# A change to a kernel

A Trainium2 kernel in raw Bass. Each change is traced through the code before it is run; then its result is given, and at the end why.

## The inputs

From the reference program:

~~~python
kernel_name = 'mk_flamingo_gated_d1_seqx_r8_3669c9'
~~~

The reference program's inputs, by name, type and shape:

~~~text
x: float32 [32, 128, 128]
ctx_1024: float32 [32, 120, 128]
mask_SxS2_ik0: int32 [128, 120]
g_xattn: float32 [1]
g_ffn: float32 [1]
L0_xattn_Wq: float32 [128, 128]
L0_xattn_bq: float32 [128]
L0_xattn_Wk: float32 [128, 128]
L0_xattn_bk: float32 [128]
L0_xattn_Wv: float32 [128, 128]
L0_xattn_bv: float32 [128]
L0_xattn_Wo: float32 [128, 128]
L0_xattn_bo: float32 [128]
L0_ffn_gate_w: float32 [128, 8]
L0_ffn_gate_b: float32 [8]
L0_ffn_w1: float32 [8, 128, 512]
L0_ffn_b1: float32 [8, 512]
L0_ffn_w2: float32 [8, 512, 128]
L0_ffn_b2: float32 [8, 128]
~~~

## The kernel

This version passes the check below. Parts that the changes do not touch are left out, as marked.

~~~python
from contextlib import ExitStack
import concourse.bass as bass
from concourse import mybir
F32 = mybir.dt.float32
F32R = mybir.dt.float32r
I32 = mybir.dt.int32
U32 = mybir.dt.uint32
ALU = mybir.AluOpType
ACT = mybir.ActivationFunctionType
AX_X = mybir.AxisListType.X
B, LQ, D = 32, 128, 128
LK = 120
NH, DK = 16, 8
NE, FF = 8, 512
NC = FF // 128
GB = 4
NG = B // GB
HG = 4
NHG = NH // HG
NP = GB * NHG
TOK = GB * LQ
# ... lines 22 to 30 left out
SB = (6, 2)
NB = len(SB)
SB0 = [sum(SB[:b]) for b in range(NB)]
LAST = [SB0[b] + SB[b] for b in range(NB)]
TS = 256
TH = TS // 128
NTB = [(2 * n * TOK + NE * (TS - 1)) // TS for n in SB]
N0 = [sum(NTB[:b]) for b in range(NB + 1)]
NTM = max(NTB)
CAP = [n * TOK for n in SB]
NJ = max(CAP) // TS
ROWS = [NE * c + NE * TS for c in CAP]
W_B1 = FF + NC * D
W_B2 = W_B1 + NC
WROW = W_B2 + D
NW = 4
NZ = 6
# ... lines 48 to 57 stand in the diff
SUBS = [2 * TH * (n + 1) for n in NTB]
CA = NC // TH
PAIRS = 4
DRAIN_PAIRS = {32: 4, 33: 4, 34: 4, 35: 4, 36: 4, 37: 4}
NEVER = 10 ** 6
def round_plan():
    subs, pre, k = {}, {}, 0
    for b in range(NB):
        j, k = 0, max(k, GB * (LAST[b] + 1) + 5)
        if k < NR:
            pre[k - 1] = b
        while j < SUBS[b] and k < NR:
            n = 2 * DRAIN_PAIRS.get(k, PAIRS)
            subs[k] = [(b, i) for i in range(j, min(j + n, SUBS[b]))]
            j, k = j + n, k + 1
    return subs, pre
PLAN, PRE = round_plan()
ROUND_OF = {key: k for k, keys in PLAN.items() for key in keys}
PLANNED = [sum(1 for key in ROUND_OF if key[0] == b) for b in range(NB)]
FIRST_SUB = min(PLAN, default=B)
LAST_U = min(NHG * (FIRST_SUB - 1) + 1, NHG * B - 1)
STEPS = [(b, i) for b in range(NB) for i in [o[0] for o in OPENING] + list(range(SUBS[b] // 2))]
# ... lines 80 to 85 left out
def rows_out(i):
    return i - TH if i >= TH else None
ZT_THROUGH = [sum(1 for key in STEPS[:m + 1] if rows_in(*key)) for m in range(len(STEPS))]
YO_THROUGH = [sum(1 for key in STEPS[:m + 1] if rows_out(key[1]) is not None) for m in range(len(STEPS))]
STEP_OF_ROWS = {(b, q): m for m, (b, i) in enumerate(STEPS) for q in rows_in(b, i)}
def step_round(b, i):
    if i < 0:
        return min([k for k, c in PRE.items() if c == b], default=NEVER)
    return ROUND_OF.get((b, 2 * i + 1), NEVER)
LATE_STEP = min(m for m, key in enumerate(STEPS) if step_round(*key) >= LATE)
LATE_U = min(TH * N0[b] + i for b in range(NB) for i in range(TH * NTB[b]) if ROUND_OF.get((b, 2 * i), NEVER) >= LATE)
# ... lines 97 to 102 left out
def tile_of(n):
    b = max(b for b in range(NB) if N0[b] <= n)
    return b, n - N0[b]
def rows_of(q):
    b, i = tile_of(q // TH)
    return b, TH * i + q % TH
def in_u(n):
# ... lines 110 to 116 stand in the diff
    G, p = divmod(k, GB)
    found = []
    for one in EXTRAS[p]:
        F = G + one[1] if one else -1
        if one and (0 < F if one[0] in FIRST else 0 <= F) and F < NG:
# ... lines 122 to 133 left out
def wait(eng, sem, value):
    if value > 0:
        eng.wait_ge(sem, value)
def build(nc, x, ctx, mask, g_x, g_f, wq, bq, wk, bk, wv, bv, wo, bo, gate_w, gate_b, w1, b1, w2, b2,
          ident, sel, iota, hmask, out):
    with ExitStack() as es:
        def sb(name, shape, dt=F32):
            return es.enter_context(nc.sbuf_tensor(name, shape, dt))
        def ps(name):
# ... lines 143 to 150 stand in the diff
        ctx_sb = sb("ctx_sb", [LK, B, D])
        I = sb("I", [128, 128])
        I_r = sb("I_r", [128, 128], F32R)
# ... lines 154 to 159 stand in the diff
        one_f = sb("one_f", [128, 128])
        jt = sb("jt", [128, NJ])
        ones = sb("ones", [128, 128], F32R)
        ebase = sb("ebase", [128, NB, NE])
# ... lines 164 to 167 left out
        mask_i = sb("mask_i", [128, LK], I32)
# ... lines 169 to 179 left out
        wv_sb = sb("wv_sb", [128, D])
        bv_sb = sb("bv_sb", [128, 1])
        bvb = sb("bvb", [128, 128])
        wo_sb = sb("wo_sb", [128, D])
        bo_sb = sb("bo_sb", [128, D])
# ... lines 185 to 187 left out
        b2t = sb("b2t", [NE, D])
# ... lines 189 to 192 left out
        rstd1 = sb("rstd1", [128, 2, GB])
        stat2 = sb("stat2", [128, GB, 6])
# ... lines 195 to 201 stand in the diff
        Kb = sb("Kb", [128, 2, HG, KEYS])
        Kt = sb("Kt", [128, KEYS])
# ... lines 204 to 206 left out
        P = sb("P", [128, 4, HG, LK])
        PT = sb("PT", [LK, NPT, HG * LQ])
        orec = sb("orec", [128, LQ])
        OT = sb("OT", [128, TOK])
        xb = sb("xb", [128, GB, D])
# ... lines 212 to 215 left out
        idx = sb("idx", [128, GB, 8], U32)
        idxf = sb("idxf", [128, GB, 2])
# ... lines 218 to 221 left out
        pw = sb("pw", [128, NG, 2, GB])
        hot = sb("hot", [128, NG, 2, GB, NE])
        Mh = sb("Mh", [128, GB, NE], F32R)
        CU = sb("CU", [128, B + NB, NE], F32R)
# ... lines 226 to 237 stand in the diff
        tend = sb("tend", [128, NE, NE])
# ... lines 239 to 255 stand in the diff
        Eb = ps("E")
        Ob = ps("O")
# ... lines 258 to 265 left out
        zs_clear = [sem(f"zs_clear{b}") for b in range(NB)]
        out_done = sem("out_done")
        prep_dve = sem("prep_dve")
        prep_pool = sem("prep_pool")
# ... lines 270 to 289 left out
        rstd2_done = sem("rstd2_done")
        z2_done = sem("z2_done")
# ... lines 292 to 295 left out
        table_step = sem("table_step")
        tot_read = sem("tot_read")
        scat = [sem(f"scat{r}") for r in range(2)]
        w_in = [sem(f"w_in{r}") for r in range(NW)]
        z_in = [sem(f"z_in{r}") for r in range(NZ)]
        zt_done = sem("zt_done")
        u_ready = sem("u_ready")
# ... lines 303 to 309 stand in the diff
        N_FIRST = 16 * 8
        N_CONST = 16 * 10
        N_WPK = 16 * (NE + 3)
        X_PARTS = ((GB, 2 * GB), (2 * GB, B))
        C_PARTS = ((0, GB), (GB, 2 * GB), (2 * GB, B))
        def group_x(G):
            return X[:, G * GB:(G + 1) * GB, :]
        def batch_x(G, i):
            return X[:, G * GB + i, :]
        def bank(*key):
            return Sb[ENTRY[key]] if ENTRY[key] < NHG else Eb
        def ready(eng, *key):
            eng.wait_ge(e_ready, ENTRY[key] + 1)
        def freed(eng, *key):
            eng.wait_ge(e_free, ENTRY[key] + 1)
        def copied(eng, n):
            if n >= 0 and n % NHG:
                eng.wait_ge(pt_act, (NHG - 1) * (n // NHG) + n % NHG)
            elif n >= 0:
                eng.wait_ge(pt_dve, n // NHG + 1)
        def t_bank(n):
            return Ub if in_u(n) else Tb
        def u_bank(a):
# ... lines 333 to 342 stand in the diff
            sp.dma_start(I[:], ident).then_inc(in_first, 16)
            for dst, src in ((wk_sb[:], wk[:, :, 0:32]), (bk_raw[:], bk), (wq_sb[:], wq[:, :, 0:32]), (bq_raw[:], bq),
                             (hm[:], hmask), (wv_sb[:], wv)):
                sp.dma_start(dst, src).then_inc(in_first, 16)
            b0, b1_ = C_PARTS[0]
            sp.dma_start(ctx_sb[:, b0:b1_, :], ctx[b0:b1_].rearrange("b k d -> k b d")).then_inc(in_ctx[0], 16)
            sp.dma_start(mask_i[:], mask).then_inc(in_const, 16)
            for dst, src in ((gx, g_x), (gf, g_f), (bo_sb, bo), (bg_sb, gate_b), (iota_sb, iota)):
                sp.dma_start(dst[:], src.partition_broadcast(128)).then_inc(in_const, 16)
            for dst, src in ((wo_sb[:], wo), (bv_sb[:], bv), (wg_sb[:], gate_w), (b2_sb[:], b2)):
                sp.dma_start(dst, src).then_inc(in_const, 16)
            for r, (b0, b1_) in enumerate(X_PARTS):
# ... lines 355 to 364 stand in the diff
                        sp.dma_start(wpk[e, :, FF:W_B1].rearrange("p (c d) -> p c d", c=NC),
                                     w2[e].rearrange("(c p) d -> p c d", p=128)).then_inc(wpk_done, 16)
                    sp.dma_start(wpk[:, :, W_B1:W_B2].rearrange("e p c -> p e c"),
                                 b1.rearrange("p (e c) -> p e c", e=NE)).then_inc(wpk_done, 16)
                    sp.wait_ge(b2t_done, 1)
                    sp.dma_start(b2d, b2t[:]).then_inc(b2d_done, 16)
                    sp.wait_ge(b2d_done, 16)
                    sp.dma_start(wpk[:, :, W_B2:WROW].rearrange("e p d -> p e d"),
                                 b2d.partition_broadcast(128)).then_inc(wpk_done, 16)
# ... lines 374 to 380 stand in the diff
            def load_z(n):
                b, i = tile_of(n)
                if i == 0:
                    for q in range(2):
                        sp.wait_ge(scat[q], 16 * 2 * GB * ((LAST[b] + 1 - q) // 2))
                if n >= NZ:
                    c, j = tile_of(n - NZ)
                    sp.wait_ge(zt_done, ZT_THROUGH[STEP_OF_ROWS[c, TH * j + TH - 1]])
# ... lines 389 to 420 stand in the diff
            def entry(*key):
                if ENTRY[key] >= len(FIRST):
                    pe.wait_ge(e_free, ENTRY[key])
                return bank(*key)
            def z_entry(G):
                a = entry("Z", G)
                pe.wait_ge(z1_done, G + 1)
                for i in range(GB):
                    last = nc.tensor.transpose(a[:, i * LQ:(i + 1) * LQ], z1[:, i, :], I[:])
                last.then_inc(e_ready, 1)
            def c_entry(G):
                a = entry("C", G)
                pe.wait_ge(in_ctx[min(G, 2)], 16)
                for i in range(GB):
                    last = nc.tensor.transpose(a[:, i * LK:(i + 1) * LK], ctx_sb[:, G * GB + i, :], I[0:LK, 0:LK])
                last.then_inc(e_ready, 1)
# ... lines 437 to 444 left out
            def v_entry(G):
                a = entry("V", G)
                freed(pe, "C", G)
                for i in range(GB):
                    last = mm(a[0:LK, i * D:(i + 1) * D], cT[:, i * LK:(i + 1) * LK], wv_sb[:], start=True, stop=True)
                last.then_inc(e_ready, 1)
# ... lines 451 to 467 left out
            def transposes(n):
                pe.wait_ge(s_free, n + 1)
                copied(pe, prior_t(n))
                for j in range(HG):
                    last = nc.tensor.transpose(t_bank(n)[0:LK, j * LQ:(j + 1) * LQ], P[:, n % 4, j, :], I[:])
                last.then_inc(t_ready, 1)
            begun = {"batches": 0, "step": None}
            def steps_read():
                if begun["step"] is not None:
                    wait(pe, yo_done, YO_THROUGH[begun["step"]])
                    wait(pe, zt_done, ZT_THROUGH[begun["step"]])
            def values(k):
# ... lines 480 to 486 left out
                for g in range(NHG):
                    for j in range(HG):
                        mm(Ob[32 * j:32 * j + 32, 0:LQ], Vm[:, G % 2, i * HG + j, 32 * g:32 * g + 32],
                           PT[:, (NHG * k + g) % NPT, j * LQ:(j + 1) * LQ],
                           start=(g == 0), stop=(g == NHG - 1), tile_position=(0, 32 * j))
            def sums(k):
                steps_read()
                begun["batches"] = k + 1
                for g in range(NHG):
                    for j in range(HG):
                        last = mm(Ob[32 * j:32 * j + 32, LQ:2 * LQ], oneV[:, g, :],
                                  PT[:, (NHG * k + g) % NPT, j * LQ:(j + 1) * LQ],
                                  start=(g == 0), stop=(g == NHG - 1), tile_position=(0, 32 * j))
                last.then_inc(pv_done, 1)
            def proj_entry(G):
                a = entry("PROJ", G)
                pe.wait_ge(o_free, at(G, GB, GB) + 1)
                for i in range(GB):
                    last = mm(a[:, i * D:(i + 1) * D], OT[:, i * LQ:(i + 1) * LQ], wo_sb[:], start=True, stop=True)
                last.then_inc(e_ready, 1)
            def z2_entry(F):
# ... lines 508 to 514 stand in the diff
                freed(pe, "Z2", F)
                for i in range(GB):
                    last = mm(a[:, i * NE:(i + 1) * NE], z2T[:, i * LQ:(i + 1) * LQ], wg_sb[:], start=True, stop=True)
                last.then_inc(e_ready, 1)
            def rank_entry(F):
                a, c0 = entry("RANK", F), F * GB + sb_of(F)
                pe.wait_ge(route_step, at(F, ROUTE, R_COUNT))
                mm(a[:, 0:GB * NE], tri[:], Mh[:].rearrange("p i e -> p (i e)"), start=True, stop=False)
                last = mm(a[:, 0:GB * NE], ones[:], CU[:, c0:c0 + GB, :].rearrange("p i e -> p (i e)"), start=False,
                          stop=True)
                if F + 1 in LAST:
                    last = mm(a[:, GB * NE:(GB + 1) * NE], ones[:], CU[:, c0 + GB, :], start=True, stop=True)
                last.then_inc(e_ready, 1)
            entries = {"Z": z_entry, "C": c_entry, "K": k_entry, "Q": q_entry, "V": v_entry, "PROJ": proj_entry,
                       "Z2": z2_entry, "GATE": gate_entry, "RANK": rank_entry}
            def first_product(b, i):
                n, a = N0[b] + i // TH, TH * N0[b] + i
                pe.wait_ge(w_in[n % NW], 16 * (n // NW + 1))
                pe.wait_ge(zt_done, ZT_THROUGH[STEP_OF_ROWS[b, TH * (i // TH) + TH - 1]])
                before = prior(a, late_u)
                if before is not None:
# ... lines 536 to 540 left out
                for c in range(CA):
                    h = i % TH * CA + c
                    last = mm(u_bank(a)[:, c * TS:(c + 1) * TS], wbuf[:, n % NW, h * 128:(h + 1) * 128],
                              zT[:, n % 2, :], start=True, stop=True)
                last.then_inc(u_ready, 1)
            def y_step(b, i):
# ... lines 547 to 549 left out
                if before is not None:
                    wait(pe, yo_done, YO_THROUGH[before])
                    wait(pe, zt_done, ZT_THROUGH[before])
                if m == LATE_STEP:
                    pe.wait_ge(s_free, NHG * B)
# ... lines 555 to 557 left out
                q = rows_out(i)
                if q is not None:
                    n, h = N0[b] + q // TH, q % TH
                    pe.wait_ge(h_done, NC * (n + 1))
                    for c in range(NC):
                        last = mm(y[:, 2 * 128:3 * 128], H[:, n % 2, c, h * 128:(h + 1) * 128],
                                  wbuf[:, n % NW, FF + c * D:FF + (c + 1) * D], start=(c == 0), stop=(c == NC - 1))
                for q in rows_in(b, i):
# ... lines 566 to 572 stand in the diff
                    i, q = divmod(j, 2)
                    if q == 1:
                        y_step(b, i)
                    elif i < TH * NTB[b]:
                        first_product(b, i)
            def round_(k):
                ks = PLAN.get(k, [])
                old, new = 0 <= k - 1 < B, k + 1 < B
                first, middle, last = entries_of(k)
# ... lines 582 to 588 left out
                for g in range(NHG - 1):
# ... lines 590 to 592 left out
                    if k < B:
# ... lines 594 to 613 left out
            nc.tensor.transpose(Tb[0:NE, 0:D], b2_sb[:], I[:]).then_inc(b2p_ready, 1)
            pe.wait_ge(prep_dve, 13)
            mm(Ob[:, 0:D], bvb[:], wo_sb[:], start=True, stop=True).then_inc(bvo_ready, 1)
# ... lines 617 to 630 left out
        def _(act):
            def exps(n):
                act.wait_ge(max_done, n + 1)
                wait(act, t_ready, n - 3)
# ... lines 635 to 639 left out
            def copy_pt(n):
                act.wait_ge(t_ready, n + 1)
                wait(act, pv_done, n // NHG - 1)
                nc.scalar.copy(PT[:, n % NPT, :], t_bank(n)[0:LK, :]).then_inc(pt_act, 1)
            def evict(name, G):
# ... lines 645 to 652 left out
                elif name == "K":
                    ready(act, *key)
                    wait(act, kb_done, G)
# ... lines 656 to 662 left out
            def hidden(b, i):
                n, a = N0[b] + i // TH, TH * N0[b] + i
                act.wait_ge(u_ready, a + 1)
                if n >= 2:
                    c, j = tile_of(n - 2)
                    act.wait_ge(y_ready, STEP[c, TH * (j + 1) + TH - 1] + 1)
                for c in range(CA):
                    h = i % TH * CA + c
                    nc.scalar.activation(H[:, n % 2, h, :], u_bank(a)[:, c * TS:(c + 1) * TS], ACT.Relu,
                                         bias=wbuf[:, n % NW, W_B1 + h:W_B1 + h + 1]).then_inc(h_done, 1)
# ... lines 673 to 677 left out
            def round_(k):
                ks = PLAN.get(k, [])
                G, p = divmod(k, GB)
                first, _, last = entries_of(k)
# ... lines 682 to 712 left out
            nc.scalar.copy(b2t[:], Tb[0:NE, 0:D]).then_inc(b2t_done, 1)
# ... lines 714 to 719 left out
        def _(pool):
            def rstd(mv, r, done, G):
                nc.gpsimd.tensor_tensor(r[:, 0, :], mv[:, :, 1], eps4[:], ALU.add).then_inc(done, 1)
                pool.wait_ge(done, at(G, 2, 1))
                nc.gpsimd.tensor_tensor(r[:, 1, :], r[:, 0, :], mhalf4[:], ALU.pow).then_inc(done, 1)
            def normalise(dst, G, mv, r, done, r_done):
                pool.wait_ge(r_done, at(G, 2, 2))
                for i in range(GB):
                    ins = nc.gpsimd.tensor_scalar(dst[:, i, :], batch_x(G, i), mv[:, i, 0:1], r[:, 1, i:i + 1],
                                                  ALU.subtract, ALU.mult)
                ins.then_inc(done, 1)
            def masked_keys(G):
# ... lines 732 to 734 left out
                for j in range(HG):
                    ins = nc.gpsimd.tensor_scalar(Kb[:, G % 2, j, :], Kt[:], hm[:, j:j + 1], None, ALU.mult)
                ins.then_inc(kb_done, 1)
            def residual_base(G):
                if G >= 1:
                    freed(pool, "PROJ", G - 1)
                nc.gpsimd.tensor_tensor(xb[:], group_x(G), bo_sb[:].unsqueeze(1).broadcast_to((128, GB, D)),
                                        ALU.add).then_inc(xb_done, 1)
            def scatter(F, part, parts):
                if part == 0:
                    b = sb_of(F)
                    if F in SB0:
                        pool.wait_ge(zs_clear[b], 16)
                    pool.wait_ge(z2_done, F + 1)
                    pool.wait_ge(route_step, at(F, ROUTE, R_POS))
                for i in range(GB):
                    for k in range(2):
                        if (2 * i + k) * parts // (2 * GB) != part:
                            continue
# ... lines 754 to 771 stand in the diff
                if 0 <= G + F < NG and G + F + 1 not in LAST:
                    for part in parts:
                        scatter(G + F, part, GB)
                if p == 2 and 0 <= G - 1 < NG:
                    pool.wait_ge(ln2_step, at(G - 1, 2, 2))
# ... lines 777 to 783 stand in the diff
                if p == 2 and G + 1 < NG:
                    masked_keys(G + 1)
                if p == 3 and G + 2 < NG:
                    pool.wait_ge(ln1_step, at(G + 2, 2, 2))
                    rstd(mv1, rstd1, rstd1_done, G + 2)
                    ready(pool, "Z", G + 1)
# ... lines 790 to 802 stand in the diff
                nc.gpsimd.memset(oneV[:, g, DK * g:DK * g + DK], 1.0)
            nc.gpsimd.memset(Vm[:], 0.0).then_inc(const_done, 1)
            pool.wait_ge(const_done, 2)
            for G in range(2):
                pool.wait_ge(ln1_step, at(G, 2, 2))
                rstd(mv1, rstd1, rstd1_done, G)
                if G == 0:
                    normalise(z1, 0, mv1, rstd1, z1_done, rstd1_done)
                    masked_keys(0)
                else:
                    ready(pool, "Z", 0)
                    normalise(z1, 1, mv1, rstd1, z1_done, rstd1_done)
            pool.wait_ge(prep_dve, 16)
# ... lines 816 to 823 stand in the diff
            def apart():
                v.memset(spare[0:1, :], 0.0)
            def stats(stat, mv, G, step):
                for i in range(GB):
                    ins = v.bn_stats(stat[:, i, :], batch_x(G, i))
# ... lines 829 to 842 left out
            def row_max(n):
# ... lines 844 to 846 left out
                v.tensor_reduce(nmax[:, n % 4, :], Sb[n % NHG][:, 0:HG * LK].rearrange("p (j k) -> p j k", j=HG),
                                AX_X, ALU.max, negate=True).then_inc(max_done, 1)
            def copy_pt(n):
                dve.wait_ge(t_ready, n + 1)
                wait(dve, pv_done, n // NHG - 1)
                v.tensor_copy(PT[:, n % NPT, :], t_bank(n)[0:LK, :]).then_inc(pt_dve, 1)
            def unload(k):
                dve.wait_ge(pv_done, k + 1)
                G, i = divmod(k, GB)
                v.reciprocal(orec[:], Ob[:, LQ:2 * LQ]).then_inc(orec_done, 1)
# ... lines 857 to 859 left out
                v.tensor_tensor(OT[:, i * LQ:(i + 1) * LQ], Ob[:, 0:LQ], orec[:], ALU.mult).then_inc(o_free, 1)
            def residual(G):
                ready(dve, "PROJ", G)
                dve.wait_ge(xb_done, G + 1)
                v.tensor_tensor(group_x(G), bank("PROJ", G)[:].rearrange("p (i d) -> p i d", i=GB), xb[:],
                                ALU.add).then_inc(e_free, 1)
            def route(F, part):
                count = [(0, 0, ROUTE_1, R_COUNT, R_COUNT, R_POS)[part]]
                def then(ins, needed=True):
                    count[0] += 1
                    ins.then_inc(route_step, 1)
                    if needed:
                        dve.wait_ge(route_step, at(F, ROUTE, count[0]))
                if part == 0:
                    ready(dve, "GATE", F)
                    v.tensor_tensor(gs[:], bank("GATE", F)[:, 0:GB * NE].rearrange("p (i e) -> p i e", i=GB),
                                    bg_sb[:].unsqueeze(1).broadcast_to((128, GB, NE)),
                                    ALU.add).then_inc(e_free, 1)
                elif part == 1:
# ... lines 879 to 889 left out
                    assert count[0] == ROUTE_1
                elif part == 2:
                    dve.wait_ge(route_step, at(F, ROUTE, ROUTE_1))
                    c0 = F * GB + sb_of(F)
                    for k in range(2):
                        ins = v.tensor_tensor(hot[:, F, k, :, :], iota_sb[:].unsqueeze(1).broadcast_to((128, GB, NE)),
                                              idxf[:, :, k].unsqueeze(2).broadcast_to((128, GB, NE)), ALU.is_equal)
                    then(ins)
                    then(v.tensor_tensor(Mh[:], hot[:, F, 0, :, :], hot[:, F, 1, :, :], ALU.add))
                    for i in range(GB):
                        then(v.tensor_tensor(CU[:, c0 + i + 1, :], CU[:, c0 + i, :].bitcast(F32),
                                             Mh[:, i, :].bitcast(F32), ALU.add))
                    assert count[0] == R_COUNT
                elif part == 3:
                    ready(dve, "RANK", F)
                    ins = v.tensor_tensor(pe8[:], bank("RANK", F)[:, 0:GB * NE].rearrange("p (i e) -> p i e", i=GB),
                                          ebase[:, sb_of(F), :].unsqueeze(1).broadcast_to((128, GB, NE)), ALU.add)
                    if F + 1 in LAST:
                        ins = v.tensor_copy(tot[:], bank("RANK", F)[:, GB * NE:(GB + 1) * NE])
                    ins.then_inc(e_free, 1)
                elif part == 4:
# ... lines 911 to 916 stand in the diff
                    dve.wait_ge(ediff_done, F + 1)
                    then(v.tensor_scalar(esum[:], ediff[:], 1.0, None, ALU.add))
                    then(v.reciprocal(prec[:], esum[:]))
                    then(v.tensor_scalar(pw[:, F, 0, :], prec[:], tf[:, 0:1], None, ALU.mult))
                    then(v.tensor_tensor(pw[:, F, 1, :], pw[:, F, 0, :], ediff[:], ALU.mult), False)
# ... lines 922 to 928 stand in the diff
                    if needed:
                        dve.wait_ge(table_step, NTAB * b + count[0])
                if part == 0:
                    freed(dve, "RANK", SB0[b] + BG - 1)
                    v.tensor_tensor(tcmp[:], jt[:].unsqueeze(1).broadcast_to((128, NE, NJ)),
                                    tot[:].unsqueeze(2).broadcast_to((128, NE, NJ)),
                                    ALU.is_lt).then_inc(tot_read, 1)
                    dve.wait_ge(tot_read, b + 1)
                    then(v.tensor_reduce(nt8[:], tcmp[:], AX_X, ALU.add))
                    then(v.tensor_tensor(tend[:], upto[:], nt8[:].unsqueeze(1).broadcast_to((128, NE, NE)), ALU.mult))
                    then(v.tensor_reduce(end8[:], tend[:], AX_X, ALU.add))
                    assert count[0] == 3
                elif part == 1:
                    then(v.tensor_tensor(icmp[:, 0:NT, :], end8[:].unsqueeze(1).broadcast_to((128, NT, NE)),
# ... lines 943 to 967 stand in the diff
                y = y_bank(m)
                dve.wait_ge(y_ready, m + 1)
# ... lines 970 to 975 stand in the diff
                    elif len(rows) == 2:
                        ins = v.tensor_copy(zT[:], y[:, 2 * 128:4 * 128].rearrange("p (h q) -> p h q", h=2))
                    else:
                        ins = v.tensor_copy(zT[:, n % 2, h * 128:(h + 1) * 128], y[:, 3 * 128:4 * 128])
                    ins.then_inc(zt_done, 1)
# ... lines 981 to 988 stand in the diff
                    i, q = divmod(j, 2)
                    if q == 1:
                        y_step(b, i)
# ... lines 992 to 1001 stand in the diff
                G, p = divmod(k, GB)
                first, middle, _ = entries_of(k)
                if k < B:
# ... lines 1005 to 1008 left out
                if 0 <= k - 1 < B:
                    unload(k - 1)
                step(ks[1:2])
                if k < B:
# ... lines 1013 to 1015 left out
                if p < 3 and 0 <= G - 2 < NG:
                    route(G - 2, {0: 2, 1: 4, 2: 5}[p])
                if p == 1 and G - 2 == NG - 1:
                    route(G - 2, 5)
                step(ks[3:4])
                if p == 1 and G - 1 in LAST:
                    table(sb_of(G - 2), 0)
                    if G >= NG:
                        table(sb_of(G - 2), 1)
                step(ks[5:6])
# ... lines 1026 to 1038 stand in the diff
                if p == 1 and 0 <= G - 1 < NG:
                    freed(dve, "PROJ", G - 1)
                    apart()
                    stats(stat2, mv2, G - 1, ln2_step)
                if p == 2 and G + 2 < NG:
# ... lines 1044 to 1046 left out
                if p == 3 and 0 <= G - 1 < NG:
# ... lines 1048 to 1057 left out
            isq = 1.0 / float(DK) ** 0.5
            stats(stat1, mv1, 0, ln1_step)
            made(v.tensor_scalar(wq_sb[:], wq_sb[:], isq, None, ALU.mult), False)
            for g in range(NHG):
                r = slice(32 * g, 32 * g + 32)
                v.tensor_scalar(bqn[r, :], bq_raw[r, g:g + 1], isq, None, ALU.mult)
                ins = v.tensor_copy(bkn[r, :], bk_raw[r, g:g + 1])
            made(ins)
            made(v.tensor_copy(I_r[:], I[:]), False)
            dve.wait_ge(in_const, N_CONST)
            made(v.tensor_scalar(mbias[:], mask_i[:], 0.0, MASKED, ALU.is_equal, ALU.mult))
            made(v.tensor_reduce(mtmp[:, 0:1], mbias[:], AX_X, ALU.max))
            made(v.tensor_scalar(mtmp[:, 1:2], mtmp[:, 0:1], 0.0, None, ALU.is_equal))
            made(v.reciprocal(mtmp[:, 2:3], mtmp[:, 1:2]))
            made(v.tensor_tensor(mtmp[:, 3:4], mtmp[:, 1:2], mtmp[:, 2:3], ALU.mult), False)
            made(v.tensor_copy(mb_r[:], mbias[:]), False)
# ... lines 1074 to 1081 stand in the diff
            made(v.tensor_scalar(tri[:], tri_i[:], 0.0, None, ALU.is_gt), False)
            for b in range(NB):
                v.tensor_scalar(ebase[:, b, :], it[:, 0:NE], float(CAP[b]), float(TS), ALU.mult, ALU.add)
            v.tensor_scalar(jt[:], it[:, 0:NJ], float(TS), None, ALU.mult)
            made(v.tensor_tensor(upto[:], it[:, 0:NE].unsqueeze(1).broadcast_to((128, NE, NE)),
                                 it[:, 0:NE].unsqueeze(2).broadcast_to((128, NE, NE)), ALU.is_le))
# ... lines 1088 to 1090 left out
            v.scalar_tensor_tensor(bo_sb[:], Ob[:, 0:D], mtmp[:, 3:4], bo_sb[:], ALU.mult, ALU.add).then_inc(o_free, 1)
# ... lines 1092 to 1096 left out
            for b in range(NB):
                if PLANNED[b] == 0:
                    for i, _ in OPENING:
# ... lines 1100 to 1109 stand in the diff
           L0_ffn_b1, L0_ffn_w2, L0_ffn_b2):
    import numpy as np
    import concourse.bacc as bacc
    from concourse.bass_utils import run_bass_kernel_spmd
    r = np.arange(128)
    rows = np.stack([(4 * (r // 8 % 4) + g) * DK + r % DK for g in range(NHG)])
    def stacked(w):
        return np.ascontiguousarray(np.transpose(np.asarray(w)[rows], (2, 0, 1)))
    def stacked_bias(b):
        return np.ascontiguousarray(np.asarray(b)[rows].T)
# ... lines 1120 to 1125 left out
    arrays = {
# ... lines 1127 to 1129 left out
        "wv": c(a(L0_xattn_Wv).T), "bv": c(a(L0_xattn_bv).reshape(D, 1)),
# ... lines 1131 to 1144 left out
    res = run_bass_kernel_spmd(nc, [named], core_ids=[0])
    return res.results[0]["out_0"]
~~~

## The check

Each version is built for the chip and then run in the instruction-level simulator with its race detector on. The run must end, and the outputs must be finite and agree with the reference within bounds. A version can fail by a data race, a semaphore race, a deadlock, NaN or inf, wrong values, a read of memory that it has not written, or a refusal by the build. The simulator fills memory that was never written with NaN and refuses most reads of bytes that still belong to an earlier tile.

## Change 1, to the kernel above

~~~diff
--- before.py
+++ after.py
@@ -48,10 +48,16 @@
 ROUTE_1, ROUTE = 4, 17
 R_COUNT = 10
 R_POS = 13
-NTAB, TAB_AT = 17, 11
-NYG = 16
+NTAB = 10
+ZW, Z_TOK, Z_EXP = D + 4, D, D + 1
+NYO = 6
+NDP = NYO + 4
+TRASH = 2 + NDP * TS
+UB = GB // 2
+NU = B // UB
+NYG = 6
 NPT = 8
-ZROW = 8 * D
+ZROW = 8 * ZW
 NIT = 48
 LEAD = TH + 1
 OPENING = ((-2, (0, 1)), (-1, (2,))) if TH == 2 else ((-1, (0, 1)),)
@@ -110,7 +116,10 @@
     return n % 2 == 1 and n <= LAST_U
 def prior_t(n):
     return max([m for m in range(max(n - 3, 0), n) if in_u(m) == in_u(n)], default=-1)
-NGATHER = 2 * B
+RESULTS_AT = 3
+COMBINE_FROM = 22
+def combined_by(j):
+    return min(sum(2 if m % 2 else 1 for m in range(COMBINE_FROM, j)), 2 * GB * SB0[-1])
 def sb_of(F):
     return max(b for b in range(NB) if SB0[b] <= F)
 def entries_of(k):
@@ -143,8 +152,8 @@
             return es.enter_context(nc.psum_tensor(name, [128, 512], F32))
         def sem(name):
             return es.enter_context(nc.semaphore(name))
-        zs = [nc.dram_tensor(f"zs{b}", [ROWS[b], D], F32, kind="Internal").ap() for b in range(NB)]
-        ys = [nc.dram_tensor(f"ys{b}", [NTB[b] * TS, D], F32, kind="Internal").ap() for b in range(NB)]
+        zs = [nc.dram_tensor(f"zs{b}", [ROWS[b], ZW], F32, kind="Internal").ap() for b in range(NB)]
+        res = nc.dram_tensor("res", [TRASH + 2 * B * LQ, D], F32, kind="Internal").ap()
         wpk = nc.dram_tensor("wpk", [NE, 128, WROW], F32, kind="Internal").ap()
         b2d = nc.dram_tensor("b2d", [NE, D], F32, kind="Internal").ap()
         X = sb("X", [128, B, D])
@@ -154,6 +163,8 @@
         iota_sb = sb("iota_sb", [128, NE])
         it_i = sb("it_i", [128, NIT], I32)
         it = sb("it", [128, NIT])
+        tok_i = sb("tok_i", [128, B], I32)
+        tokf = sb("tokf", [128, B])
         tri_i = sb("tri_i", [128, 128], I32)
         tri = sb("tri", [128, 128], F32R)
         zero = sb("zero", [128, ZROW])
@@ -195,7 +206,7 @@
         mv2 = sb("mv2", [128, GB, 2])
         rstd2 = sb("rstd2", [128, 2, GB])
         z1 = sb("z1", [128, GB, D])
-        z2 = sb("z2", [128, 2, GB, D])
+        z2 = sb("z2", [128, 2, GB, ZW])
         z1T = sb("z1T", [128, TOK])
         cT = sb("cT", [128, KEYS])
         Q = sb("Q", [128, 2, TOK])
@@ -226,12 +237,6 @@
         pe8 = sb("pe8", [128, GB, NE])
         pm = sb("pm", [128, 2, GB, NE])
         posf = sb("posf", [128, NG, 2, GB])
-        st8 = sb("st8", [128, NE])
-        corr = sb("corr", [128, NE])
-        hcor = sb("hcor", [128, max(SB) * 2 * GB, NE])
-        ycor = sb("ycor", [128, max(SB) * 2 * GB])
-        ysum = sb("ysum", [128, max(SB) * 2 * GB])
-        ypos = sb("ypos", [128, NG, 2, GB], U32)
         posu = sb("posu", [128, NG, 2, GB], U32)
         tcmp = sb("tcmp", [128, NE, NJ])
         nt8 = sb("nt8", [128, NE])
@@ -239,17 +244,21 @@
         end8 = sb("end8", [128, NE])
         icmp = sb("icmp", [128, NTM, NE])
         imul = sb("imul", [128, NTM, NE])
-        exf = sb("exf", [128, NTM])
+        exf = sb("exf", [128, NB, NTM])
         stf = sb("stf", [128, NTM])
         rowa = sb("rowa", [128, NTM])
         rowt = sb("rowt", [128, NTM])
         tab = sb("tab", [128, NB, 2, NTM], I32)
         wbuf = sb("wbuf", [128, NW, WROW])
-        zin = sb("zin", [128, NZ, TH, D])
+        zin = sb("zin", [128, NZ, TH, ZW])
         zT = sb("zT", [128, 2, TS])
         H = sb("H", [128, 2, NC, TS])
-        yo = sb("yo", [128, 2, TH, D])
-        yg = sb("yg", [128, NYG, D])
+        yo = sb("yo", [128, NYO, TH, D])
+        dpos = sb("dpos", [128, NDP, TH], U32)
+        dsum = sb("dsum", [128, NDP, TH])
+        own_i = sb("own_i", [128, NDP * TH], I32)
+        own = sb("own", [128, NDP, TH])
+        yg = sb("yg", [128, NYG, UB, 2, D])
         spare = sb("spare", [128, 1])
         Sb = [ps(f"S{g}") for g in range(NHG)]
         Tb = ps("T")
@@ -303,7 +312,8 @@
         h_done = sem("h_done")
         y_ready = sem("y_ready")
         yo_done = sem("yo_done")
-        y_out = [sem(f"y_out{r}") for r in range(2)]
+        dsum_done = sem("dsum_done")
+        y_out = [sem(f"y_out{r}") for r in range(NYO)]
         yg_in = [sem(f"yg_in{r}") for r in range(NYG)]
         comb_done = sem("comb_done")
         block = es.enter_context(nc.Block())
@@ -333,10 +343,11 @@
             return Tb if late_u(a) else Ub
         def y_bank(m):
             return Sb[0] if late_step(m) else Ob
-        def stores_before(b, i, r):
-            return sum(1 for n in range(N0[b] + i) if n % 2 == r)
-        def gathers_before(b):
-            return 2 * GB * SB0[b]
+        def stored(eng, tiles):
+            for r in range(NYO):
+                wait(eng, y_out[r], 16 * TH * ((tiles - r + NYO - 1) // NYO))
+        def unit_x(u):
+            return X[:, u * UB:(u + 1) * UB, :]
         @block.sync
         def _(sp):
             sp.dma_start(X[:, 0:GB, :], x[0:GB].rearrange("b q d -> q b d")).then_inc(in_first, 16)
@@ -355,10 +366,10 @@
                 sp.dma_start(X[:, b0:b1_, :], x[b0:b1_].rearrange("b q d -> q b d")).then_inc(in_x[r], 16)
                 c0, c1 = C_PARTS[r + 1]
                 sp.dma_start(ctx_sb[:, c0:c1, :], ctx[c0:c1].rearrange("b k d -> k b d")).then_inc(in_ctx[r + 1], 16)
-            sp.wait_ge(prep_pool, 3)
+            sp.wait_ge(prep_pool, 4)
             for b in range(NB):
-                sp.dma_start(zs[b].rearrange("(p n r) d -> p n (r d)", p=128, r=ZROW // D),
-                             zero[:].unsqueeze(1).broadcast_to((128, ROWS[b] // 128 * D // ZROW, ZROW))).then_inc(zs_clear[b], 16)
+                sp.dma_start(zs[b].rearrange("(p n r) d -> p n (r d)", p=128, r=ZROW // ZW),
+                             zero[:].unsqueeze(1).broadcast_to((128, ROWS[b] // 128 * ZW // ZROW, ZROW))).then_inc(zs_clear[b], 16)
                 if b == 0:
                     sp.dma_start(wpk[:, :, 0:FF], w1).then_inc(wpk_done, 16)
                     for e in range(NE):
@@ -374,7 +385,7 @@
             def load_w(n):
                 b, i = tile_of(n)
                 if i == 0:
-                    sp.wait_ge(table_step, NTAB * b + TAB_AT)
+                    sp.wait_ge(table_step, NTAB * (b + 1))
                 wait(sp, yo_done, TH * (n - NW + 1))
                 e = sp.value_load(tab[0:1, b, 1, i:i + 1], min_val=0, max_val=NE - 1)
                 sp.dma_start(wbuf[:, n % NW, :], wpk[bass.ds(e, 1)].squeeze(0)).then_inc(w_in[n % NW], 16)
@@ -389,32 +400,46 @@
                 row = sp.value_load(tab[0:1, b, 0, i:i + 1], min_val=0, max_val=ROWS[b] - TS)
                 sp.dma_start(zin[:, n % NZ, :, :], zs[b][bass.ds(row, TS)].rearrange("(h p) d -> p h d", p=128)
                              ).then_inc(z_in[n % NZ], 16)
-            def store(b, i):
-                n = N0[b] + i
-                sp.wait_ge(yo_done, TH * (n + 1))
-                sp.dma_start(ys[b][i * TS:(i + 1) * TS].rearrange("(h p) d -> p h d", p=128),
-                             yo[:, n % 2, :, :]).then_inc(y_out[n % 2], 16)
-            def result(G):
-                sp.wait_ge(comb_done, 2 * GB * (G + 1))
-                sp.dma_start(out[G * GB:(G + 1) * GB].rearrange("b q d -> q b d"), group_x(G)).then_inc(out_done, 16)
+            def load_results(u):
+                if u >= NYG:
+                    sp.wait_ge(comb_done, 2 * UB * (u - NYG + 1))
+                r0 = TRASH + 2 * LQ * UB * u
+                sp.dma_start(yg[:, u % NYG, :, :, :].rearrange("p i k d -> p i (k d)"),
+                             res[r0:r0 + 2 * LQ * UB].rearrange("(i p k) d -> p i (k d)", p=LQ, k=2)
+                             ).then_inc(yg_in[u % NYG], 16)
+            def result(u):
+                sp.wait_ge(comb_done, 2 * UB * (u + 1))
+                sp.dma_start(out[u * UB:(u + 1) * UB].rearrange("b q d -> q b d"), unit_x(u)).then_inc(out_done, 16)
             sp.wait_ge(wpk_done, N_WPK)
-            w_next = z_next = 0
+            w_next = z_next = u_next = 0
             for b in range(NB):
-                for i in range(-1, NTB[b]):
-                    if i >= 0:
-                        store(b, i)
+                for i in range(NTB[b]):
                     known = N0[b + 1]
-                    if b + 1 < NB and ROUND_OF.get((b, 2 * TH * (i + 2) - 1), NEVER) > GB * (LAST[b + 1] + 1) + 1:
+                    if b + 1 < NB and ROUND_OF.get((b, 2 * TH * (i + 1) - 1), NEVER) > GB * (LAST[b + 1] + 1) + 1:
                         known = N0[b + 2]
-                    while w_next < min(N0[b] + i + 1 + NW, known):
+                    while w_next < min(N0[b] + i + NW, known):
                         load_w(w_next)
                         w_next += 1
-                    while z_next < min(N0[b] + i + 1 + NZ, known):
+                    while z_next < min(N0[b] + i + NZ, known):
                         load_z(z_next)
                         z_next += 1
-            for G in range(NG):
-                result(G)
-            sp.wait_ge(out_done, 16 * NG)
+                    if b and i >= RESULTS_AT:
+                        if u_next == 0:
+                            stored(sp, N0[b])
+                        while u_next < 2 * SB0[b] and (u_next < NYG or 2 * UB * (u_next - NYG + 1) <= combined_by(2 * TH * i)):
+                            load_results(u_next)
+                            u_next += 1
+            while u_next < 2 * SB0[-1]:
+                load_results(u_next)
+                u_next += 1
+            for u in range(u_next):
+                result(u)
+            stored(sp, N0[NB])
+            for u in range(u_next, NU):
+                load_results(u)
+            for u in range(u_next, NU):
+                result(u)
+            sp.wait_ge(out_done, 16 * NU)
         @block.tensor
         def _(pe):
             mm = nc.tensor.matmul
@@ -508,7 +533,7 @@
                 a = entry("Z2", F)
                 pe.wait_ge(z2_done, F + 1)
                 for i in range(GB):
-                    last = nc.tensor.transpose(a[:, i * LQ:(i + 1) * LQ], z2[:, F % 2, i, :], I[:])
+                    last = nc.tensor.transpose(a[:, i * LQ:(i + 1) * LQ], z2[:, F % 2, i, 0:D], I[:])
                 last.then_inc(e_ready, 1)
             def gate_entry(F):
                 a = entry("GATE", F)
@@ -566,7 +591,7 @@
                     n, h = N0[b] + q // TH, q % TH
                     c0 = 3 if i != OPENING[0][0] else 2 + (TH * N0[b] + q) % 2
                     pe.wait_ge(z_in[n % NZ], 16 * (n // NZ + 1))
-                    last = nc.tensor.transpose(y[:, c0 * 128:(c0 + 1) * 128], zin[:, n % NZ, h, :], I[:])
+                    last = nc.tensor.transpose(y[:, c0 * 128:(c0 + 1) * 128], zin[:, n % NZ, h, 0:D], I[:])
                 last.then_inc(y_ready, 1)
             def pair(keys):
                 for b, j in keys:
@@ -754,18 +779,15 @@
                         nc.gpsimd.indirect_dma_start(
                             out=zs[sb_of(F)], out_offset=bass.IndirectOffsetOnAxis(ap=posu[:, F, k, i:i + 1], axis=0),
                             in_=z2[:, F % 2, i, :], in_offset=None).then_inc(scat[F % 2], 16)
-            def gather(n):
-                i, k = divmod(n, 2)
-                b = sb_of(i // GB)
-                if n == 2 * GB * SB0[b]:
-                    pool.wait_ge(table_step, NTAB * (b + 1))
-                    for q in range(2):
-                        pool.wait_ge(y_out[q], 16 * stores_before(b, NTB[b], q))
-                wait(pool, comb_done, n - NYG + 1)
+            def scatter_out(b, i):
+                q = rows_out(i)
+                if q is None:
+                    return
+                n, h = N0[b] + q // TH, q % TH
+                pool.wait_ge(yo_done, TH * N0[b] + q + 1)
                 nc.gpsimd.indirect_dma_start(
-                    out=yg[:, n % NYG, :], out_offset=None, in_=ys[b],
-                    in_offset=bass.IndirectOffsetOnAxis(ap=ypos[:, i // GB, k, i % GB:i % GB + 1], axis=0),
-                ).then_inc(yg_in[n % NYG], 16)
+                    out=res, out_offset=bass.IndirectOffsetOnAxis(ap=dpos[:, n % NDP, h:h + 1], axis=0),
+                    in_=yo[:, n % NYO, h, :], in_offset=None).then_inc(y_out[n % NYO], 16)
             def round_(k):
                 G, p = divmod(k, GB)
                 F, parts = SCATTERS[p]
@@ -777,7 +799,7 @@
                     rstd(mv2, rstd2, rstd2_done, G - 1)
                     if G >= 3:
                         pool.wait_ge(scat[(G - 1) % 2], 16 * 2 * GB * ((G - 1) // 2))
-                    normalise(z2[:, (G - 1) % 2, :, :], G - 1, mv2, rstd2, z2_done, rstd2_done)
+                    normalise(z2[:, (G - 1) % 2, :, 0:D], G - 1, mv2, rstd2, z2_done, rstd2_done)
                 if G - 1 in LAST:
                     for part in LAST_SCATTERS[p] if G < NG else range(GB) if p == 1 else ():
                         scatter(G - 2, part, GB)
@@ -790,13 +812,19 @@
                     normalise(z1, G + 2, mv1, rstd1, z1_done, rstd1_done)
                 if p == 3 and G < NG:
                     residual_base(G)
+                for b, j in PLAN.get(k, []):
+                    if j % 2:
+                        scatter_out(b, j // 2)
             nc.gpsimd.memset(eps4[:], EPS)
             nc.gpsimd.memset(mhalf4[:], -0.5)
             nc.gpsimd.iota(it_i[:], pattern=[[1, NIT]], base=0, channel_multiplier=0).then_inc(prep_pool, 1)
             nc.gpsimd.iota(tri_i[:], pattern=[[1, 128]], base=0, channel_multiplier=-1).then_inc(prep_pool, 1)
+            nc.gpsimd.iota(tok_i[:], pattern=[[2 * LQ, B]], base=TRASH, channel_multiplier=2)
+            nc.gpsimd.iota(own_i[:], pattern=[[128, NDP * TH]], base=2, channel_multiplier=1).then_inc(prep_pool, 1)
             nc.gpsimd.memset(zero[:], 0.0).then_inc(prep_pool, 1)
             for b in range(NB):
                 nc.gpsimd.memset(CU[:, SB0[b] * GB + b, :].bitcast(F32), 0.0)
+            nc.gpsimd.memset(z2[:, :, :, D:ZW], 0.0)
             nc.gpsimd.memset(oneV[:], 0.0).then_inc(const_done, 1)
             pool.wait_ge(const_done, 1)
             for g in range(NHG):
@@ -816,8 +844,10 @@
             pool.wait_ge(o_free, 1)
             for k in range(NR):
                 round_(k)
-            for n in range(NGATHER):
-                gather(n)
+            for b in range(NB):
+                for j in range(PLANNED[b], SUBS[b]):
+                    if j % 2:
+                        scatter_out(b, j // 2)
         @block.vector
         def _(dve):
             v = nc.vector
@@ -911,6 +941,9 @@
                     freed(dve, "RANK", F)
                     then(v.tensor_tensor(pm[:], hot[:, F, :, :, :], pe8[:].unsqueeze(1).broadcast_to((128, 2, GB, NE)), ALU.mult))
                     then(v.tensor_reduce(posf[:, F, :, :], pm[:], AX_X, ALU.add))
+                    dve.wait_ge(z2_done, F + 1)
+                    v.tensor_copy(z2[:, F % 2, :, Z_TOK], tokf[:, F * GB:(F + 1) * GB])
+                    v.tensor_copy(z2[:, F % 2, :, Z_EXP], idxf[:, :, 0])
                     then(v.tensor_copy(posu[:, F, :, :], posf[:, F, :, :]), False)
                     assert count[0] == R_POS
                 else:
@@ -922,7 +955,7 @@
                     assert count[0] == ROUTE
             def table(b, part):
                 NT, BG = NTB[b], SB[b]
-                count = [(0, 3, 7, 13)[part]]
+                count = [(0, 3, 7)[part]]
                 def then(ins, needed=True):
                     count[0] += 1
                     ins.then_inc(table_step, 1)
@@ -943,25 +976,14 @@
                                          it[:, 0:NT].unsqueeze(2).broadcast_to((128, NT, NE)), ALU.is_le))
                     then(v.tensor_tensor(imul[:, 0:NT, :], icmp[:, 0:NT, :], nt8[:].unsqueeze(1).broadcast_to((128, NT, NE)),
                                          ALU.mult), False)
-                    then(v.tensor_reduce(exf[:, 0:NT], icmp[:, 0:NT, :], AX_X, ALU.add))
+                    then(v.tensor_reduce(exf[:, b, 0:NT], icmp[:, 0:NT, :], AX_X, ALU.add))
                     then(v.tensor_reduce(stf[:, 0:NT], imul[:, 0:NT, :], AX_X, ALU.add))
                     assert count[0] == 7
                 elif part == 2:
-                    then(v.scalar_tensor_tensor(rowa[:, 0:NT], exf[:, 0:NT], float(CAP[b] // TS), it[:, 0:NT], ALU.mult, ALU.add))
-                    then(v.tensor_scalar(tab[:, b, 1, 0:NT], exf[:, 0:NT], float(NE - 1), None, ALU.min), False)
+                    then(v.scalar_tensor_tensor(rowa[:, 0:NT], exf[:, b, 0:NT], float(CAP[b] // TS), it[:, 0:NT], ALU.mult, ALU.add))
+                    v.tensor_scalar(tab[:, b, 1, 0:NT], exf[:, b, 0:NT], float(NE - 1), None, ALU.min)
                     then(v.tensor_tensor(rowt[:, 0:NT], rowa[:, 0:NT], stf[:, 0:NT], ALU.subtract))
-                    then(v.tensor_scalar(tab[:, b, 0, 0:NT], rowt[:, 0:NT], float(TS), float(TS), ALU.mult, ALU.add))
-                    then(v.tensor_tensor(st8[:], end8[:], nt8[:], ALU.subtract))
-                    then(v.scalar_tensor_tensor(corr[:], st8[:], float(TS), ebase[:, b, :], ALU.mult, ALU.subtract))
-                    assert count[0] == 13
-                else:
-                    gs_of = slice(SB0[b], SB0[b] + BG)
-                    m = BG * 2 * GB
-                    then(v.tensor_tensor(hcor[:, 0:m, :], hot[:, gs_of, :, :, :].rearrange("p g k i e -> p (g k i) e"),
-                                         corr[:].unsqueeze(1).broadcast_to((128, m, NE)), ALU.mult))
-                    then(v.tensor_reduce(ycor[:, 0:m], hcor[:, 0:m, :], AX_X, ALU.add))
-                    then(v.tensor_tensor(ysum[:, 0:m], ycor[:, 0:m], posf[:, gs_of, :, :].rearrange("p g k i -> p (g k i)"), ALU.add))
-                    then(v.tensor_copy(ypos[:, gs_of, :, :].rearrange("p g k i -> p (g k i)"), ysum[:, 0:m]), False)
+                    then(v.tensor_scalar(tab[:, b, 0, 0:NT], rowt[:, 0:NT], float(TS), float(TS), ALU.mult, ALU.add), False)
                     assert count[0] == NTAB
             def y_step(b, i):
                 m = STEP[b, i]
@@ -970,6 +992,12 @@
                 rows = rows_in(b, i)
                 if rows:
                     n, h = N0[b] + rows[-1] // TH, rows[-1] % TH
+                    if rows[0] % TH == 0:
+                        v.scalar_tensor_tensor(dsum[:, n % NDP, :], zin[:, n % NZ, :, Z_EXP], exf[:, b, n - N0[b]:n - N0[b] + 1],
+                                               zin[:, n % NZ, :, Z_TOK], ALU.not_equal, ALU.add).then_inc(dsum_done, 1)
+                    if h == TH - 1:
+                        dve.wait_ge(dsum_done, n + 1)
+                        v.tensor_tensor(dpos[:, n % NDP, :], dsum[:, n % NDP, :], own[:, n % NDP, :], ALU.max)
                     wait(dve, u_ready, TH * (n - 1))
                     if len(rows) == 2 and TH == 2:
                         ins = v.tensor_copy(zT[:, n % 2, :], y[:, 2 * 128:4 * 128])
@@ -981,8 +1009,8 @@
                 q = rows_out(i)
                 if q is not None:
                     n, h = N0[b] + q // TH, q % TH
-                    wait(dve, y_out[n % 2], 16 * stores_before(b, q // TH, n % 2))
-                    v.tensor_tensor(yo[:, n % 2, h, :], y[:, 2 * 128:3 * 128], wbuf[:, n % NW, W_B2:WROW],
+                    wait(dve, y_out[n % NYO], 16 * TH * (n // NYO))
+                    v.tensor_tensor(yo[:, n % NYO, h, :], y[:, 2 * 128:3 * 128], wbuf[:, n % NW, W_B2:WROW],
                                     ALU.add).then_inc(yo_done, 1)
             def step(keys):
                 for b, j in keys:
@@ -992,10 +1020,11 @@
             def combine(m):
                 i, k = divmod(m, 2)
                 G, r = divmod(i, GB)
-                dve.wait_ge(yg_in[m % NYG], 16 * (m // NYG + 1))
+                u = i // UB
+                dve.wait_ge(yg_in[u % NYG], 16 * (u // NYG + 1))
                 if k:
                     dve.wait_ge(comb_done, m)
-                v.scalar_tensor_tensor(batch_x(G, r), yg[:, m % NYG, :], pw[:, G, k, r:r + 1], batch_x(G, r),
+                v.scalar_tensor_tensor(batch_x(G, r), yg[:, u % NYG, i % UB, k, :], pw[:, G, k, r:r + 1], batch_x(G, r),
                                        ALU.mult, ALU.add).then_inc(comb_done, 1)
             def round_(k):
                 ks = PLAN.get(k, [])
@@ -1026,13 +1055,10 @@
                 if p == 1 and G - 1 in LAST and G >= NG:
                     table(sb_of(G - 2), 2)
                 step(ks[7:8])
-                if p == 1 and G - 1 in LAST and G >= NG:
-                    table(sb_of(G - 2), 3)
                 if p == 2 and G - 1 in LAST and G < NG:
                     table(sb_of(G - 2), 1)
                 if p == 3 and G - 1 in LAST and G < NG:
                     table(sb_of(G - 2), 2)
-                    table(sb_of(G - 2), 3)
                 if k in PRE:
                     for i, _ in OPENING:
                         y_step(PRE[k], i)
@@ -1074,8 +1100,10 @@
             dve.wait_ge(tanh_done, 2)
             made(v.tensor_scalar(wo_sb[:], wo_sb[:], tx[:, 0:1], None, ALU.mult), False)
             made(v.tensor_scalar(bo_sb[:], bo_sb[:], tx[:, 0:1], None, ALU.mult), False)
-            dve.wait_ge(prep_pool, 3)
+            dve.wait_ge(prep_pool, 4)
             v.memset(one_f[:], 1.0)
+            v.tensor_copy(tokf[:], tok_i[:])
+            v.tensor_copy(own[:].rearrange("p n h -> p (n h)"), own_i[:])
             made(v.tensor_copy(it[:], it_i[:]))
             made(v.tensor_scalar(bvb[:], one_f[:], bv_sb[:, 0:1], None, ALU.mult), False)
             made(v.tensor_copy(ones[:], one_f[:]), False)
@@ -1100,10 +1128,11 @@
                         y_step(b, i)
                 for j in range(PLANNED[b], SUBS[b]):
                     step([(b, j)])
-                    if b == NB - 1 and j >= 24 and j % 3 and c < 2 * GB * SB0[b]:
-                        combine(c)
-                        c += 1
-            for n in range(c, NGATHER):
+                    if b == NB - 1 and j >= COMBINE_FROM:
+                        while c < combined_by(j + 1):
+                            combine(c)
+                            c += 1
+            for n in range(c, 2 * B):
                 combine(n)
 def kernel(x, ctx_1024, mask_SxS2_ik0, g_xattn, g_ffn, L0_xattn_Wq, L0_xattn_bq, L0_xattn_Wk, L0_xattn_bk,
            L0_xattn_Wv, L0_xattn_bv, L0_xattn_Wo, L0_xattn_bo, L0_ffn_gate_w, L0_ffn_gate_b, L0_ffn_w1,
~~~

### Trace

1. The hunks in order.
   - Constants: NTAB 17→10, ZW=132, NYO=6, NDP=10, TRASH=2562, UB=2, NU=16, NYG=6, ZROW=1056.
   - Helper `combined_by` is added.
   - DRAM: `zs` rows widen to 132, and `ys` becomes one `res`.
   - SBUF: `tok_i`, `tokf`, `dpos`, `dsum`, `own_i`, `own` are new; `z2`, `zin`, `yo`, `yg`, `exf` grow; `st8` to `ypos` go.
   - Semaphores: `dsum_done` is added, `y_out` has 6, `yg_in` has 6.
   - SP: clear shape, `table_step` wait, loss of `store`, and new `load_results`, `stored`, `result`.
   - PE: transposes read 0:D.
   - Pool: gathers become `scatter_out`; iotas and a memset are added.
   - DVE: tags written into `z2`, shorter `table`, `dsum`/`dpos` in `y_step`, `combine` by unit.

2. Sizes. NTB = (6144+2040)//256 = 31 and (2048+2040)//256 = 15, so N0 = [0, 31, 46]. SBUF growth is 4096 (`yo`) + 4096 (`yg`) + 128 + 128 + 192 + 256 + 320 + 124, less 2240 removed, which is 7100 bytes per partition. Some declarations are left out, so the total cannot be formed. The largest visible ones (X, ctx, wbuf, PT, Kb, zin, yg, H, P, yo and Vm as its indexing implies) make about 140 KiB, under 208 KiB.

3. The clear. ROWS = 26624 and 10240. Per partition that is 208 and 80 rows, in blocks of 8: 26 and 10. `ROWS//128*ZW//ZROW` gives 208*132//1056 = 26 and 10. Both sides match.

4. Is `prep_pool` counted right? The increments are it_i 1, tri_i 2, own_i 3, zero 4. `tok_i` has none, but own_i follows it on the same Pool queue, each core takes instructions in order, and completion needs all eight cores. SP and DVE both wait 4. `tokf` and `own` are written before `made(v.tensor_copy(it[:], ...))`, whose wait precedes their later reads.

5. Row tags. `tok_i` is 2562 + 2p + 256b, at most 2562+254+7936 = 10752. With k=1 that is 10753, the last row of `res` (10754 rows). DVE writes Z_TOK and Z_EXP after `z2_done >= F+1` and before the posu copy that brings route_step to R_POS (10, then pm 11, posf 12, posu 13). Pool's scatter waits for R_POS. Does the tag write overtake an older scatter of the same z2 slot? Pool's normalise waits `scat[(G - 1) % 2]` before z2_done, which orders it. Pad columns D+2 and D+3 come from the Pool memset, followed by a memset incrementing const_done and a wait. `idxf` is last read in part 4; the visible calls put part 4 at p=1. The lines issuing part 1 are left out.

6. Table counts. Part 2 has rowa 8, rowt 9, tab row 10 = NTAB. The expert row has no increment but precedes rowt on DVE, so `NTAB * (b + 1)` covers it. `exf` now has a b index, so table(1) does not overwrite values batch 0 still reads.

7. Destination values. `(Z_EXP != exf) + Z_TOK` gives token row + 0 for the first expert and + 1 for the second. For padding it gives 0 or 1, and `max` with own (2 to 2561) sends it to trash. A tile beyond the used ones has exf = 8, reads the cleared tail and also goes to trash. Values stay below 2^24, exact in fp32. Both SBUF inputs start at partition 0, so no quadrant hang arises.

8. First trips of `y_step`. Opening (0,1): dsum tile 0, wait 1, dpos tile 0. Opening (2): dsum tile 1 reads both halves of zin; PE waited on the tile's full z_in before y_ready. With LEAD 3 (rows_in's body is left out), step 0 takes row 3, waits dsum_done 2 and writes dpos tile 1. Batch 1 opens with n=31, count 32. The zin slot is released by zt_done of the second half, a later DVE instruction than dsum.

9. Can `dpos` be overwritten under a scatter's offset read? dpos of n is written at step 2n-2, when yo of tile n-3 is complete. yo of tile n-4 waited y_out for tile n-10, which has the same dpos slot. Closed. The same chain orders trash rows: scatter n follows yo n, which follows the y_out wait covering n-10. NDP = NYO+4 matches this.

10. `yo` reuse. `16 * TH * (n // NYO)` equals all earlier increments of that slot: tile 13 waits 64 on y_out[1], from tiles 1 and 7. Can tile 31's increments satisfy `stored(sp, 31)` early? On slot 1 it wants 160, from 1, 7, 13, 19, 25. Tile 31's yo itself waits 160 first, so its scatter comes later. Not possible.

11. Pool rounds now end by waiting on yo_done. Planned rounds run 33 to 37. In round 37 Pool waits for route part 4 of group 7; DVE reaches it needing only y_out of tiles six back, two or more rounds earlier at two tiles a round. z2 of group 7 is made in round 34. No later Pool round feeds an earlier yo in the printed lines.

12. SP without `store`. Shifting i by one preserves the loads: the bound is N0+i+NW. At b=1, i=3, load_w of local tile 6 needs yo of local tile 2, row 5 at step 7, sub 15. DVE first combines at sub 22, so units 0–5 are loaded without a cycle.

13. Middle trip: unit 6 needs comb_done 4. combined_by(24)=3, combined_by(28)=9, so SP issues units 6 and 7 at i=7, reached after yo row 13, sub 31. DVE wants combine 24 at sub 38. Unit 9: combined_by(36)=21 at i=9, reached after sub 39, wanted at sub 46. Unit 11: i=10, reached after sub 43, wanted at sub 51. No cycle.

14. Last trip. DVE stops at 48 in the loop, 12 units. SP writes results 0–11, waits `stored(46)`, loads 12–15 (unit 15 waits comb_done 40, already met), then DVE finishes 48–63. Slot reuse waits 4(u-5), exactly every combine of unit u-6.

15. Load layout. r0 = 2562+512u and "(i p k) d" match 256 rows per batch and 2 per token. Batch 0's scatters write every row of units 0–11 before the read, each token having two distinct experts.

16. Does a batch 1 scatter race with the loads of `res`? Its rows are those of batches 24–31 or trash, disjoint from units 0–11. Only a detector treating an indirect write as the whole tensor would object; eight unordered scatters per group into one `zs` in the passing code, several in flight, argue against that.

17. Weighing. No failing step was found. The riskiest access is the indirect write to shared trash rows and recycled `dpos`, closed by `wait(dve, y_out[n % NYO], 16 * TH * (n // NYO))`. What remains is the detector's view of `res` and left-out lines. The forecast is a pass.

Verdict before the run: it passes the check (chance of passing: 83 in 100).

### Result

The version passed the check. It also gave the right result on a Trainium2 chip.

## Why change 1 passed

A near version read memory that it had not written, or went out of bounds:

~~~text
RuntimeError: Attempt to read data for sbuf tensor z2 (id: 56) accessed memory that's partially uninitialized
~~~

From that version to this one (the hunks that bear on the fault; 9 others are left out):

~~~diff
--- before.py
+++ after.py
@@ -813,8 +820,10 @@
             nc.gpsimd.iota(it_i[:], pattern=[[1, NIT]], base=0, channel_multiplier=0).then_inc(prep_pool, 1)
             nc.gpsimd.iota(tri_i[:], pattern=[[1, 128]], base=0, channel_multiplier=-1).then_inc(prep_pool, 1)
-            nc.gpsimd.iota(tok_i[:], pattern=[[2 * LQ, B]], base=TRASH, channel_multiplier=2).then_inc(prep_pool, 1)
+            nc.gpsimd.iota(tok_i[:], pattern=[[2 * LQ, B]], base=TRASH, channel_multiplier=2)
+            nc.gpsimd.iota(own_i[:], pattern=[[128, NDP * TH]], base=2, channel_multiplier=1).then_inc(prep_pool, 1)
             nc.gpsimd.memset(zero[:], 0.0).then_inc(prep_pool, 1)
             for b in range(NB):
                 nc.gpsimd.memset(CU[:, SB0[b] * GB + b, :].bitcast(F32), 0.0)
+            nc.gpsimd.memset(z2[:, :, :, D:ZW], 0.0)
             nc.gpsimd.memset(oneV[:], 0.0).then_inc(const_done, 1)
             pool.wait_ge(const_done, 1)
~~~

The deciding line is `nc.gpsimd.memset(z2[:, :, :, D:ZW], 0.0)`. `ZW` is D + 4 = 132, and each routing scatter sends whole rows with `in_=z2[:, F % 2, i, :]`. The Pool's `normalise` writes columns 0 to 127, and DVE writes `Z_TOK` = 128 and `Z_EXP` = 129. Nothing else writes columns 130 and 131.

The near version has the same widths, writers and full-row read, but no memset. Its message, "sbuf tensor z2 ... partially uninitialized", names that tensor. The message does not name the instruction; the scatter is the likely reader, since the PE transposes read only `0:D`. The rule comes from the message and the check: every byte that a DMA like this scatter reads from SBUF must have been written, even padding that no one uses.

The memset is ordered. The next Pool instruction, the `oneV` memset, increments `const_done`, and the Pool waits for it. DVE writes its tags only after `dve.wait_ge(z2_done, F + 1)`, and the scatter waits for `R_POS`.

The other delicate place is reuse. Tile n writes its `dpos` slot once the results of tile n-3 are complete, and tile n-4 had already waited for the scatters of tile n-10. `TRASH = 2 + NDP * TS` gives each of those ten slots its own padding rows.

The trace in hindsight. The forecast was right. Step 5 decided it: it accounts for columns D+2 and D+3 by the Pool memset, the very line the near version lacks. The trace ranked `dpos` and the trash rows as riskier.

Step 11 rested partly on `NR`, which is left out, and step 8 on the body of `rows_in`. Step 2 could form no space total, and the build settles that doubt. Step 16 argued the detector's view of indirect writes from the passing code; the pass settles that for the simulator, and the chip run gave the right result.

To carry over. When a row is widened with extra columns and then moved whole by DMA, list who writes each column, padding included, and check that the write is ordered before the first full-width read.
